# A change to a kernel

A Trainium2 kernel in raw Bass. Each change is traced through the code before it is run; then its result is given, and at the end why.

## The inputs

The reference program's inputs, by name, type and shape:

~~~text
dense_ctx: float32 [2048, 16]
ids: int32 [2048, 32]
tbl_0: float32 [1250, 64]
tbl_1: float32 [1000, 64]
tbl_2: float32 [1250, 64]
tbl_3: float32 [12500, 64]
tbl_4: float32 [1250, 64]
tbl_5: float32 [1250, 64]
tbl_6: float32 [125000, 64]
tbl_7: float32 [125000, 64]
tbl_8: float32 [1250, 64]
tbl_9: float32 [125000, 64]
tbl_10: float32 [1250, 64]
tbl_11: float32 [1250, 64]
tbl_12: float32 [12500, 64]
tbl_13: float32 [1000, 64]
tbl_14: float32 [12500, 64]
tbl_15: float32 [1250, 64]
tbl_16: float32 [12500, 64]
tbl_17: float32 [12500, 64]
tbl_18: float32 [1000, 64]
tbl_19: float32 [12500, 64]
tbl_20: float32 [1250, 64]
tbl_21: float32 [1000, 64]
tbl_22: float32 [1250, 64]
tbl_23: float32 [12500, 64]
tbl_24: float32 [1250, 64]
tbl_25: float32 [1000, 64]
tbl_26: float32 [1250, 64]
tbl_27: float32 [1250, 64]
tbl_28: float32 [1000, 64]
tbl_29: float32 [1250, 64]
tbl_30: float32 [1000, 64]
tbl_31: float32 [1000, 64]
W_top1: float32 [512, 512]
b_top1: float32 [512]
W_top2: float32 [512, 256]
b_top2: float32 [256]
W_top3: float32 [256, 1]
L0_rec_W: float32 [496, 64, 64]
~~~

## The kernel

This version passes the check below. Lines that stand in the diff are not repeated here, as marked.

~~~python
from contextlib import ExitStack
import concourse.bass as bass
import concourse.mybir as mybir
import numpy as np
F32 = mybir.dt.float32
F32R = mybir.dt.float32r
I32 = mybir.dt.int32
ALU = mybir.AluOpType
ACT = mybir.ActivationFunctionType
F, D, P = 32, 64, 128
BATCH, BLK = 2048, 512
# ... lines 12 to 19 stand in the diff
QCH = 16
NCH = NQUAD // QCH
# ... lines 22 to 32 stand in the diff
    i, m = DUOS[d]
    return [pair_index(i, j) if j > i else None for j in (2 * m, 2 * m + 1)]
EMPTY = [d for d in range(NDUO) if halves(d)[0] is None]
def quad_runs(n):
    runs = []
    for c, p in enumerate(h for d in range(4 * n, 4 * n + 4) for h in halves(d)):
        if p is None:
            continue
        if runs and runs[-1][0] + runs[-1][2] == c and runs[-1][1] + runs[-1][2] == p:
            runs[-1][2] += 1
        else:
            runs.append([c, p, 1])
    return [(c * D, p, k) for c, p, k in runs]
def quad_spans(n):
    spans = []
    for c, _, k in quad_runs(n):
        if spans and spans[-1][1] == c:
            spans[-1][1] = c + k * D
        else:
            spans.append([c, c + k * D])
# ... lines 53 to 120 stand in the diff
            def store_z(b, c):
                sp.wait_ge(z_copied, NCH * b + c + 1)
                sp.dma_start(z_dram[b, :, c, :], z_out[:, :]).then_inc(z_stored, 16)
            for n in range(NQUAD):
                if n >= NWRAW:
                    sp.wait_ge(w_ready, n - NWRAW + 1)
# ... lines 127 to 138 stand in the diff
                    lower, upper = halves(d)
                    if lower is None:
                        sp.dma_start(w1_dram[r, c, :].rearrange("(a n) -> a n", n=D), zeros).then_inc(w1_moved, 16)
                        sp.dma_start(w1_dram[r + 1:r + 2, c, :], w_top1[upper:upper + 1, :]).then_inc(w1_moved, 16)
# ... lines 143 to 153 stand in the diff
            nc.gpsimd.memset(pick[:, :], 0.0).then_inc(const_set, 1)
            pool.wait_ge(const_set, 2)
            nc.gpsimd.affine_select(out=ident[:, :], in_=ident[:, :], compare_op=ALU.not_equal, fill=1.0,
                                    base=0, pattern=[[-1, P]], channel_multiplier=1).then_inc(consts, 1)
            pool.wait_ge(consts, 1)
# ... lines 159 to 181 stand in the diff
                body(b)
        @block.scalar
        def _(act):
# ... lines 185 to 250 stand in the diff
                            step = m1 - m0
# ... lines 252 to 389 stand in the diff
                pe.wait_ge(h1_ready, K1 * (b + 1))
                for q in range(K2):
                    n = K2 * b + q
                    if n >= 2:
                        pe.wait_ge(h2_ready, n - 1)
                    for c in range(K1):
                        last = nc.tensor.matmul(h2_ps[:, n % 2, :], w2[:, c, q * P:(q + 1) * P], h1T[:, b % 2, c, :],
                                                start=c == 0, stop=c == K1 - 1)
                    last.then_inc(h2_in_psum, 1)
                pe.wait_ge(h2_ready, K2 * (b + 1))
# ... lines 400 to 433 stand in the diff
    nc = bacc.Bacc("TRN2", target_bir_lowering=False, num_devices=1)
    arrays, tensors = {}, {}
    for name, value in inputs.items():
        a = np.ascontiguousarray(value)
        arrays[f"in_{name}"] = a
        tensors[name] = nc.dram_tensor(f"in_{name}", a.shape, mybir.dt.from_np(a.dtype), kind="ExternalInput").ap()
    tensors["y"] = nc.dram_tensor("out_y", (BATCH, 1), F32, kind="ExternalOutput").ap()
    build(nc, tensors)
    result = run_bass_kernel_spmd(nc, [arrays], core_ids=[0])
    return result.results[0]["out_y"]
~~~

## The check

Each version is built for the chip and then run in the instruction-level simulator with its race detector on. The run must end, and the outputs must be finite and agree with the reference within bounds. A version can fail by a data race, a semaphore race, a deadlock, NaN or inf, wrong values, a read of memory that it has not written, or a refusal by the build. The simulator fills memory that was never written with NaN and refuses most reads of bytes that still belong to an earlier tile.

## Change 1, to the kernel above

~~~diff
--- before.py
+++ after.py
@@ -12,8 +12,10 @@
 NBLK = BATCH // BLK
 TB = BLK // P
 DUO = 2 * D
+NPAIR = F * (F - 1) // 2
+NM = F // 2
 GROUPS = list(range(F - 2, -1, -1))
-DUOS = [(i, m) for i in GROUPS for m in range((i + 1) // 2, F // 2)]
+DUOS = [(i, m) for i in GROUPS for m in sorted(range((i + 1) // 2, NM), reverse=i == 0)]
 NDUO = len(DUOS)
 NUNIT = NDUO // 2
 NQUAD = NDUO // 4
@@ -22,11 +24,15 @@
 NGRP = len(GROUPS)
 FIRST = {i: next(d for d, (g, _) in enumerate(DUOS) if g == i) for i in GROUPS}
 LAST = {i: max(d for d, (g, _) in enumerate(DUOS) if g == i) for i in GROUPS}
-NRAW = 4
+LAST_UNIT = {m: max(d for d, (_, k) in enumerate(DUOS) if k == m) // 2 for m in range(NM)}
+NROWS = 4
 NWRAW = 2
 NPROD = 4
-NLEFT = 2
-LAG = 2
+NLEFT = 3
+NTWICE = 3
+LAG = 4
+W_AHEAD = 3
+W_PART = 4 * QCH
 def pair_index(i, j):
     return i * F - i * (i + 1) // 2 + (j - i - 1)
 def halves(d):
@@ -53,68 +59,136 @@
     return spans
 def z_row(d):
     return d // (4 * QCH), 32 * (d % 4) + 2 * (d // 4 % QCH)
+def twice_slots():
+    slots, place = {}, 0
+    for i in GROUPS:
+        slots[i] = place % NTWICE
+        place += 2 if i in (8, 5) else 1
+    return slots
+SLOT = twice_slots()
+def before_in_ring(slots, order, x):
+    at = order.index(x)
+    for k in range(at - 1, at - 1 - len(order), -1):
+        if slots[order[k]] == slots[x]:
+            return (0 if k >= 0 else -1), order[k]
 def block_steps():
-    steps = [("twin", F // 2 - 1), ("f", F - 2), ("x", F // 2 - 1), ("twin", F // 2 - 2)]
-    n = 0
-    for i in GROUPS:
-        if i > 0:
-            if (i - 1) % 2 == 0:
-                steps.append(("x", (i - 1) // 2))
-            steps.append(("f", i - 1))
-            if (i - 1) % 2 == 0 and i > 1 and i < F - 1:
-                steps.append(("twin", (i - 1) // 2 - 1))
-        for d in range(FIRST[i], LAST[i] + 1):
-            steps.append(("left", d))
-            if d == 4 * n + 3 + LAG:
-                steps.append(("sum", n))
-                n += 1
-    return steps + [("sum", k) for k in range(n, NQUAD)]
+    before = {d: [] for d in range(NDUO)}
+    at_x = {}
+    for i in GROUPS[2:]:
+        _, user = before_in_ring(SLOT, GROUPS, i)
+        at = FIRST[min(i + 2, F - 2)] if user != i + 2 else FIRST[i + 1]
+        if i % 2 == 1:
+            at = max(at, at_x[i // 2] + 8)
+        at = min(at, FIRST[i])
+        before[at].append(("f", i, 0))
+        if i % 2 == 0 and i > 0:
+            at_x[i // 2 - 1] = at
+            before[at].append(("x", i // 2 - 1, 0))
+            before[min(at + 4, FIRST[i - 1])].append(("lo", i // 2 - 1, 0))
+    for at, kind, v in ((4, "x", NM - 1), (6, "lo", NM - 1), (8, "f", F - 2), (8, "x", NM - 2),
+                        (11, "lo", NM - 2), (13, "f", F - 3)):
+        before[FIRST[0] + at].append((kind, v, 1))
+    steps = []
+    for d in range(NDUO):
+        steps += before[d] + [("left", d, 0)]
+        n, rest = divmod(d - 3 - LAG, 4)
+        if rest == 0:
+            steps.append(("sum", n % NQUAD, 0 if n >= 0 else -1))
+    return steps
+PROLOGUE = [("x", NM - 1, 0), ("lo", NM - 1, 0), ("f", F - 2, 0),
+            ("x", NM - 2, 0), ("lo", NM - 2, 0), ("f", F - 3, 0)]
+STEPS = block_steps()
+def steps_of(first, last):
+    steps = [s for s in STEPS if not (first and s[2] < 0) and not (last and s[2] > 0)]
+    if last:
+        steps += [(kind, v, 0) for kind, v, o in STEPS if o < 0]
+    return (PROLOGUE if first else []) + steps
+F_COUNT = {i: F - 1 - i for i in GROUPS}
+X_COUNT = {m: NM - m for m in range(NM)}
 def wait(engine, semaphore, value):
     if not isinstance(value, int) or value > 0:
         engine.wait_ge(semaphore, value)
-STEPS = block_steps()
-F_COUNT = {i: F - 1 - i for i in GROUPS}
-X_COUNT = {m: F // 2 - m for m in range(F // 2)}
-def interactions(nc, ids, tables, w_pair, w_top1, z_dram, w1_dram):
+def over_blocks(engine, body):
+    body(0, True, False)
+    with engine.Fori(1, NBLK - 1) as b:
+        body(b, False, False)
+    body(NBLK - 1, False, True)
+def build(nc, t):
+    H1, H2 = t["W_top2"].shape
+    ND = t["dense_ctx"].shape[1]
+    K1, K2 = H1 // P, H2 // P
+    tables = [t[f"tbl_{f}"] for f in range(F)]
+    w_top1 = t["W_top1"]
+    z_dram = nc.dram_tensor("z_dram", (NBLK, P, NCH, BLK), F32, kind="Internal").ap()
+    w1_dram = nc.dram_tensor("w1_dram", (P, NCH, H1), F32, kind="Internal").ap()
     with ExitStack() as ctx:
         sb = lambda name, shape, dt=F32: ctx.enter_context(nc.sbuf_tensor(name, shape, dt))
         ps = lambda name, shape: ctx.enter_context(nc.psum_tensor(name, shape, F32))
         sem = lambda name: ctx.enter_context(nc.semaphore(name))
-        w_split = sb("w_split", [P, NDUO, DUO], F32R)
+        ident = sb("ident", [P, P])
+        pick = sb("pick", [P, 64])
         w_raw = sb("w_raw", [P, NWRAW, 4 * DUO])
-        xT = sb("xT", [P, F // 2, BLK])
-        x_split = sb("x_split", [P, 2, 2, BLK], F32R)
-        rows = sb("rows", [P, NRAW, TB, 4, D])
+        xT = sb("xT", [P, NM, BLK])
+        x_parts = sb("x_parts", [P, 2, BLK], F32R)
+        x_twice = sb("x_twice", [P, NTWICE, 2, BLK], F32R)
+        rows = sb("rows", [P, NROWS, TB, 2, D])
         prod = sb("prod", [P, NPROD, 2, BLK])
         z_out = sb("z_out", [P, BLK])
         ids_now = sb("ids_now", [P, TB, F], I32)
-        ident = sb("ident", [P, P])
-        pick = sb("pick", [P, 64])
+        with nc.sbuf_tensor("w_split_a", [P, W_PART, DUO], F32R) as w_a, \
+                nc.sbuf_tensor("w_split_b", [P, NDUO - W_PART, DUO], F32R) as w_b:
+            pass
+        w1 = sb("w1", [P, NCH, H1])
+        w2 = sb("w2", [P, K1, H2])
+        w1d = sb("w1d", [ND, H1])
+        w3 = sb("w3", [P, K2])
+        b1 = sb("b1", [P, K1])
+        b2 = sb("b2", [P, K2])
+        dense = sb("dense", [P, BATCH // P, ND])
+        zT = [sb(f"zT{b}", [P, NCH, BLK]) for b in range(NBLK)]
+        h1T = sb("h1T", [P, 2, K1, BLK])
+        h2T = sb("h2T", [P, 2, K2, BLK])
+        denseT = sb("denseT", [ND, BATCH])
+        y_sb = sb("y_sb", [1, BATCH])
+        N_TOP_IN = 7
+        def w_cols(d, a, e):
+            part, d = (w_a, d) if d < W_PART else (w_b, d - W_PART)
+            return part[:, :, :].rearrange("p d c -> p (d c)")[:, DUO * d + a:DUO * d + e]
         left = ps("left", [P, 2 * NLEFT, BLK])
         z_ps = ps("z_ps", [P, BLK])
-        f_ps = ps("f_ps", [P, 2, BLK])
         x_ps = ps("x_ps", [P, BLK])
+        h1_ps, h2_ps, y_ps, d_ps = left[:, 0:2, :], left[:, 2:4, :], left[0:1, 4, :], x_ps[0:ND, :]
         ids_loaded = sem("ids_loaded")
         const_set = sem("const_set")
         consts = sem("consts")
         w_zeroed = sem("w_zeroed")
-        rows_loaded = [sem(f"rows_loaded{r}") for r in range(NRAW)]
+        rows_loaded = [sem(f"rows_loaded{r}") for r in range(NROWS)]
         w_loaded = [sem(f"w_loaded{r}") for r in range(NWRAW)]
         w_hi = sem("w_hi")
         w_ready = sem("w_ready")
         pairs_begun = sem("pairs_begun")
-        twinned = sem("twinned")
-        f_in_psum = sem("f_in_psum")
         x_in_psum = sem("x_in_psum")
-        f_hi = sem("f_hi")
+        x_ready = sem("x_ready")
+        x_hi = sem("x_hi")
+        x_lo = sem("x_lo")
         f_ready = sem("f_ready")
-        x_ready = sem("x_ready")
         left_done = sem("left_done")
         prod_ready = sem("prod_ready")
         sum_done = sem("sum_done")
         z_copied = sem("z_copied")
         z_stored = sem("z_stored")
         w1_moved = sem("w1_moved")
+        top_in = sem("top_in")
+        zT_in = [sem(f"zT_in{b}") for b in range(NBLK)]
+        d_in_psum = sem("d_in_psum")
+        d_ready = sem("d_ready")
+        h1_in_psum = sem("h1_in_psum")
+        h1_ready = sem("h1_ready")
+        h2_in_psum = sem("h2_in_psum")
+        h2_ready = sem("h2_ready")
+        y_in_psum = sem("y_in_psum")
+        y_ready = sem("y_ready")
+        y_out = sem("y_out")
         block = ctx.enter_context(nc.Block())
         @block.sync
         def _(sp):
@@ -127,12 +201,12 @@
                 for c, p, k in quad_runs(n):
                     for half in (0, D):
                         sp.dma_start(w_raw[half:half + D, n % NWRAW, c:c + k * D].rearrange("d (p e) -> d p e", e=D),
-                                     w_pair[p:p + k, :, :].rearrange("p d e -> d p e")).then_inc(w_loaded[n % NWRAW], 16)
+                                     t["L0_rec_W"][p:p + k, :, :].rearrange("p d e -> d p e")).then_inc(w_loaded[n % NWRAW], 16)
                 if n % QCH == 8 and n > QCH:
                     store_z(0, n // QCH - 1)
             store_z(0, NCH - 1)
             sp.wait_ge(w_zeroed, 1)
-            zeros = w_split[0:8, EMPTY[0], 0:D].bitcast(F32)
+            zeros = w_cols(EMPTY[0], 0, D)[0:8, :].bitcast(F32)
             for c in range(NCH):
                 for d in range(4 * QCH * c, 4 * QCH * (c + 1)):
                     _, r = z_row(d)
@@ -143,11 +217,33 @@
                     else:
                         sp.dma_start(w1_dram[r:r + 2, c, :], w_top1[lower:lower + 2, :]).then_inc(w1_moved, 16)
                 store_z(1, c)
-            with sp.Fori(2, NBLK) as b:
+            with sp.Fori(2, NBLK - 1) as b:
                 for c in range(NCH):
                     store_z(b, c)
+            store_z(NBLK - 1, 0)
+            sp.wait_ge(left_done, NDUO * (NBLK - 1) + W_PART)
+            sp.wait_ge(w1_moved, 16 * (NDUO + len(EMPTY)))
+            sp.wait_ge(z_stored, 16 * NCH * (NBLK - 1))
+            sp.dma_start(w1[:, :, :], w1_dram[:, :, :]).then_inc(top_in, 16)
+            sp.dma_start(w2[:, :, :], t["W_top2"].rearrange("(k p) n -> p k n", p=P)).then_inc(top_in, 16)
+            sp.dma_start(w1d[:, :], w_top1[NPAIR:NPAIR + ND, :]).then_inc(top_in, 16)
+            sp.dma_start(dense[:, :, :], t["dense_ctx"].rearrange("(t p) k -> p t k", p=P)).then_inc(top_in, 16)
+            sp.dma_start(b1[:, :], t["b_top1"].rearrange("(k p) -> p k", p=P), allow_slow_non_contiguous=True).then_inc(top_in, 16)
+            sp.dma_start(b2[:, :], t["b_top2"].rearrange("(k p) -> p k", p=P), allow_slow_non_contiguous=True).then_inc(top_in, 16)
+            sp.dma_start(w3[:, :], t["W_top3"].rearrange("(k p) o -> p (k o)", p=P), allow_slow_non_contiguous=True).then_inc(top_in, 16)
+            for b in range(2):
+                sp.dma_start(zT[b][:, :, :], z_dram[b, :, :, :]).then_inc(zT_in[b], 16)
+            for c in range(1, NCH - 1):
+                store_z(NBLK - 1, c)
+            sp.wait_ge(left_done, NDUO * NBLK)
+            for b in range(2, NBLK - 1):
+                sp.dma_start(zT[b][:, :, :], z_dram[b, :, :, :]).then_inc(zT_in[b], 16)
+            store_z(NBLK - 1, NCH - 1)
             sp.wait_ge(z_stored, 16 * NCH * NBLK)
-            sp.wait_ge(w1_moved, 16 * (NDUO + F // 2))
+            sp.dma_start(zT[NBLK - 1][:, :, :], z_dram[NBLK - 1, :, :, :]).then_inc(zT_in[NBLK - 1], 16)
+            sp.wait_ge(y_ready, NBLK)
+            sp.dma_start(t["y"].rearrange("b o -> o b"), y_sb[:, :]).then_inc(y_out, 16)
+            sp.wait_ge(y_out, 16)
         @block.gpsimd
         def _(pool):
             nc.gpsimd.memset(ident[:, :], 0.0).then_inc(const_set, 1)
@@ -159,23 +255,22 @@
             nc.gpsimd.memset(pick[0:D, 30:31], 1.0).then_inc(consts, 1)
             pool.wait_ge(consts, 2)
             nc.gpsimd.memset(pick[D:P, 31:32], 1.0).then_inc(consts, 1)
-            ids_v = ids.rearrange("(t p) f -> p t f", p=P)
+            ids = t["ids"].rearrange("(t p) f -> p t f", p=P)
             def body(b):
-                for r in range(NRAW):
-                    wait(pool, rows_loaded[r], 16 * 2 * TB * (F // 2 // NRAW) * b)
-                pool.dma_start(ids_now[:, :, :], ids_v[:, bass.ds(b * TB, TB), :]).then_inc(ids_loaded, 16)
+                for r in range(NROWS):
+                    wait(pool, rows_loaded[r], 16 * 2 * TB * (NM // NROWS) * b)
+                pool.dma_start(ids_now[:, :, :], ids[:, bass.ds(b * TB, TB), :]).then_inc(ids_loaded, 16)
                 pool.wait_ge(ids_loaded, 16 * b + 16)
-                for s in range(F // 2):
-                    m = F // 2 - 1 - s
-                    r = s % NRAW
-                    before = 2 * (s - NRAW) + 1 if s >= NRAW else 2 * (s - NRAW + F // 2) + 1 - NGRP
-                    wait(pool, f_in_psum, NGRP * b + before)
+                for s in range(NM):
+                    m = NM - 1 - s
+                    r = s % NROWS
+                    wait(pool, x_in_psum, NM * b + s - NROWS + 1)
                     pool.sem_inc(pairs_begun, 1)
                     for f in (2 * m + 1, 2 * m):
-                        for t in range(TB):
+                        for k in range(TB):
                             pool.indirect_dma_start(
-                                rows[:, r, t, 3 * (f % 2), :], None, tables[f],
-                                bass.IndirectOffsetOnAxis(ap=ids_now[:, t, f:f + 1], axis=0),
+                                rows[:, r, k, f % 2, :], None, tables[f],
+                                bass.IndirectOffsetOnAxis(ap=ids_now[:, k, f:f + 1], axis=0),
                             ).then_inc(rows_loaded[r], 16)
             body(0)
             with pool.Fori(1, NBLK) as b:
@@ -185,66 +280,83 @@
             def split_w(n):
                 loads = sum(2 * len(quad_runs(k)) for k in range(n % NWRAW, n + 1, NWRAW))
                 act.wait_ge(w_loaded[n % NWRAW], 16 * loads)
-                flat = w_split[:, 4 * n:4 * n + 4, :].rearrange("p d c -> p (d c)")
                 for a, e in quad_spans(n):
-                    last = nc.scalar.activation(flat[:, a:e], w_raw[:, n % NWRAW, a:e], ACT.Copy)
+                    last = nc.scalar.activation(w_cols(4 * n, a, e), w_raw[:, n % NWRAW, a:e], ACT.Copy)
                 last.then_inc(w_hi, 1)
-            def body(b, with_w):
+            def body(b0, first, final):
                 w_next = 0
-                for kind, v in STEPS:
-                    if with_w and kind == "left" and v % 4 == 0:
-                        while w_next < min(NQUAD, v // 4 + 3):
+                for kind, v, o in steps_of(first, final):
+                    b = b0 + o
+                    if first and kind == "left" and v % 4 == 0:
+                        while w_next < min(NQUAD, v // 4 + W_AHEAD):
                             split_w(w_next)
                             w_next += 1
-                    if kind == "twin":
-                        s = F // 2 - 1 - v
-                        wait(act, rows_loaded[s % NRAW], 16 * 2 * TB * (F // 2 // NRAW * b + s // NRAW + 1))
-                        nc.scalar.activation(rows[:, s % NRAW, :, 1:3, :], rows[:, s % NRAW, :, 0:4:3, :],
-                                             ACT.Copy).then_inc(twinned, 1)
+                    if kind == "x":
+                        wait(act, x_in_psum, NM * b + X_COUNT[v])
+                        wait(act, prod_ready, NUNIT * b - NUNIT + LAST_UNIT[v] + 1)
+                        nc.scalar.activation(xT[:, v, :], x_ps[:, :], ACT.Copy).then_inc(x_ready, 1)
+                        nc.scalar.activation(x_parts[:, 0, :], x_ps[:, :], ACT.Copy).then_inc(x_hi, 1)
                     if kind == "f":
-                        wait(act, f_in_psum, NGRP * b + F_COUNT[v])
-                        wait(act, left_done, NDUO * b + (LAST[v + 2] + 1 if v + 2 in LAST else 0))
-                        nc.scalar.activation(x_split[:, v % 2, 0, :], f_ps[:, v % 2, :], ACT.Copy).then_inc(f_hi, 1)
-                    if kind == "x":
-                        wait(act, x_in_psum, F // 2 * b + X_COUNT[v])
-                        wait(act, prod_ready, NUNIT * b)
-                        nc.scalar.activation(xT[:, v, :], x_ps[:, :], ACT.Copy).then_inc(x_ready, 1)
+                        wait(act, x_lo, NM * b + X_COUNT[v // 2])
+                        ob, user = before_in_ring(SLOT, GROUPS, v)
+                        wait(act, left_done, NDUO * (b + ob) + LAST[user] + 1)
+                        parts = x_parts[D * (v % 2):D * (v % 2) + D, :, :]
+                        nc.scalar.activation(x_twice[0:D, SLOT[v], :, :], parts, ACT.Copy)
+                        nc.scalar.activation(x_twice[D:P, SLOT[v], :, :], parts, ACT.Copy).then_inc(f_ready, 1)
                     if kind == "sum" and v % QCH == QCH - 1:
                         c = v // QCH
                         wait(act, sum_done, NQUAD * b + v + 1)
                         wait(act, z_stored, 16 * (NCH * b + c))
                         nc.scalar.activation(z_out[:, :], z_ps[:, :], ACT.Copy).then_inc(z_copied, 1)
-            body(0, True)
-            with act.Fori(1, NBLK) as b:
-                body(b, False)
+            over_blocks(act, body)
+            for b in range(NBLK):
+                act.wait_ge(d_in_psum, b + 1)
+                nc.scalar.activation(denseT[:, b * BLK:(b + 1) * BLK], d_ps, ACT.Copy).then_inc(d_ready, 1)
+            act.wait_ge(top_in, 16 * N_TOP_IN)
+            for b in range(NBLK):
+                for q in range(K1):
+                    act.wait_ge(h1_in_psum, K1 * b + q + 1)
+                    if b >= 2:
+                        act.wait_ge(h2_in_psum, K2 * (b - 1))
+                    nc.scalar.activation(h1T[:, b % 2, q, :], h1_ps[:, (K1 * b + q) % 2, :], ACT.Relu,
+                                         bias=b1[:, q:q + 1]).then_inc(h1_ready, 1)
+                for q in range(K2):
+                    act.wait_ge(h2_in_psum, K2 * b + q + 1)
+                    if b >= 2:
+                        act.wait_ge(y_in_psum, b - 1)
+                    nc.scalar.activation(h2T[:, b % 2, q, :], h2_ps[:, (K2 * b + q) % 2, :], ACT.Relu,
+                                         bias=b2[:, q:q + 1]).then_inc(h2_ready, 1)
+                act.wait_ge(y_in_psum, b + 1)
+                nc.scalar.activation(y_sb[:, b * BLK:(b + 1) * BLK], y_ps, ACT.Copy).then_inc(y_ready, 1)
         @block.vector
         def _(dve):
             for d in EMPTY:
-                last = nc.vector.memset(w_split[:, d, 0:D].bitcast(F32), 0.0)
+                last = nc.vector.memset(w_cols(d, 0, D).bitcast(F32), 0.0)
             last.then_inc(w_zeroed, 1)
             def split_w(n):
                 dve.wait_ge(w_hi, n + 1)
-                flat = w_split[:, 4 * n:4 * n + 4, :].rearrange("p d c -> p (d c)")
                 for a, e in quad_spans(n):
-                    last = nc.vector.tensor_tensor(flat[D:P, a:e], w_raw[D:P, n % NWRAW, a:e], flat[D:P, a:e], ALU.subtract)
+                    cols = w_cols(4 * n, a, e)[D:P, :]
+                    last = nc.vector.tensor_tensor(cols, w_raw[D:P, n % NWRAW, a:e], cols, ALU.subtract)
                 last.then_inc(w_ready, 1)
-            def body(b, with_w):
+            def body(b0, first, final):
                 w_next = 0
-                for kind, v in STEPS:
-                    if with_w and kind == "left" and v % 4 == 0:
-                        while w_next < min(NQUAD, v // 4 + 3):
+                for kind, v, o in steps_of(first, final):
+                    b = b0 + o
+                    if first and kind == "left" and v % 4 == 0:
+                        while w_next < min(NQUAD, v // 4 + W_AHEAD):
                             split_w(w_next)
                             w_next += 1
-                    if kind == "f":
-                        wait(dve, f_hi, NGRP * b + F_COUNT[v])
-                        nc.vector.tensor_tensor(x_split[:, v % 2, 1, :], f_ps[:, v % 2, :], x_split[:, v % 2, 0, :],
-                                                ALU.subtract).then_inc(f_ready, 1)
+                    if kind == "lo":
+                        wait(dve, x_hi, NM * b + X_COUNT[v])
+                        nc.vector.tensor_tensor(x_parts[:, 1, :], x_ps[:, :], x_parts[:, 0, :],
+                                                ALU.subtract).then_inc(x_lo, 1)
                     if kind == "left" and v % 2 == 1:
                         u = v // 2
                         m0, m1 = DUOS[v - 1][1], DUOS[v][1]
                         wait(dve, left_done, NDUO * b + v + 1)
-                        wait(dve, x_ready, F // 2 * b + X_COUNT[min(m0, m1)])
-                        wait(dve, sum_done, NQUAD * b + max(0, (u - NPROD) // 2 + 1))
+                        wait(dve, x_ready, NM * b + X_COUNT[min(m0, m1)])
+                        wait(dve, sum_done, NQUAD * b + (u - NPROD) // 2 + 1)
                         if m0 == m1:
                             other = xT[:, m0:m0 + 1, :].to_broadcast([P, 2, BLK])
                         else:
@@ -252,138 +364,63 @@
                             other = xT[:, m0:m1 + 1:step, :] if step > 0 else xT[:, m0:m1 - 1 if m1 else None:step, :]
                         nc.vector.tensor_tensor(prod[:, u % NPROD, :, :], left[:, 2 * (u % NLEFT):2 * (u % NLEFT) + 2, :],
                                                 other, ALU.mult).then_inc(prod_ready, 1)
-            body(0, True)
-            with dve.Fori(1, NBLK) as b:
-                body(b, False)
+            over_blocks(dve, body)
         @block.tensor
         def _(pe):
             pe.wait_ge(consts, 3)
-            def body(b):
-                for kind, v in STEPS:
-                    if kind in "fx":
-                        m = v // 2 if kind == "f" else v
-                        r = (F // 2 - 1 - m) % NRAW
-                        wait(pe, twinned, F // 2 * b + F // 2 - m)
-                    if kind == "f":
-                        wait(pe, f_ready, NGRP * b + max(0, F_COUNT[v] - 2))
-                        for t in range(TB):
-                            twice = rows[:, r, t, 2 * (v % 2):2 * (v % 2) + 2, :].rearrange("p f d -> p (f d)")
-                            last = nc.tensor.transpose(f_ps[:, v % 2, t * P:(t + 1) * P], twice, ident[:, :])
-                        last.then_inc(f_in_psum, 1)
+            def body(b0, first, final):
+                for kind, v, o in steps_of(first, final):
+                    b = b0 + o
                     if kind == "x":
-                        wait(pe, x_ready, F // 2 * b + X_COUNT[v] - 1)
-                        for t in range(TB):
-                            both = rows[:, r, t, 1:3, :].rearrange("p f d -> p (f d)")
-                            last = nc.tensor.transpose(x_ps[:, t * P:(t + 1) * P], both, ident[:, :])
+                        s = NM - 1 - v
+                        wait(pe, rows_loaded[s % NROWS], 16 * 2 * TB * (NM // NROWS * b + s // NROWS + 1))
+                        wait(pe, x_ready, NM * b + X_COUNT[v] - 1)
+                        wait(pe, x_lo, NM * b + X_COUNT[v] - 1)
+                        for k in range(TB):
+                            both = rows[:, s % NROWS, k, :, :].rearrange("p f d -> p (f d)")
+                            last = nc.tensor.transpose(x_ps[:, k * P:(k + 1) * P], both, ident[:, :])
                         last.then_inc(x_in_psum, 1)
                     if kind == "left":
                         i, u = DUOS[v][0], v // 2
                         if v == FIRST[i]:
                             wait(pe, f_ready, NGRP * b + F_COUNT[i])
-                        if v % 4 == 0:
+                        if first and v % 4 == 0:
                             pe.wait_ge(w_ready, v // 4 + 1)
                         if v % 2 == 0:
-                            wait(pe, prod_ready, NUNIT * b + max(0, u - NLEFT + 1))
+                            ob, user = before_in_ring([k % NLEFT for k in range(NUNIT)], list(range(NUNIT)), u)
+                            wait(pe, prod_ready, NUNIT * (b + ob) + user + 1)
+                        place = 2 * (u % NLEFT) + v % 2
                         for part in range(2):
-                            last = nc.tensor.matmul(left[:, v % (2 * NLEFT), :], w_split[:, v, :],
-                                                    x_split[:, i % 2, part, :], start=part == 0, stop=part == 1)
+                            last = nc.tensor.matmul(left[:, place, :], w_cols(v, 0, DUO),
+                                                    x_twice[:, SLOT[i], part, :], start=part == 0, stop=part == 1)
                         last.then_inc(left_done, 1)
                     if kind == "sum":
                         wait(pe, prod_ready, NUNIT * b + 2 * v + 2)
                         k = v % QCH
                         if k == 0:
                             wait(pe, z_copied, NCH * b + v // QCH)
-                        for t in range(4):
-                            last = nc.tensor.matmul(z_ps[32 * t:32 * t + 32, :], pick[:, 30 - 2 * k:62 - 2 * k],
-                                                    prod[:, (2 * v + t // 2) % NPROD, t % 2, :],
+                        for q in range(4):
+                            last = nc.tensor.matmul(z_ps[32 * q:32 * q + 32, :], pick[:, 30 - 2 * k:62 - 2 * k],
+                                                    prod[:, (2 * v + q // 2) % NPROD, q % 2, :],
                                                     start=k == 0, stop=k == QCH - 1)
                         last.then_inc(sum_done, 1)
-            body(0)
-            with pe.Fori(1, NBLK) as b:
-                body(b)
-def top(nc, z_dram, w1_dram, dense, w_top1, b_top1, w_top2, b_top2, w_top3, y):
-    H1, H2 = w_top2.shape
-    ND = dense.shape[1]
-    K1, K2 = H1 // P, H2 // P
-    NPAIR = w_top1.shape[0] - ND
-    with ExitStack() as ctx:
-        sb = lambda name, shape, dt=F32: ctx.enter_context(nc.sbuf_tensor(name, shape, dt))
-        ps = lambda name, shape: ctx.enter_context(nc.psum_tensor(name, shape, F32))
-        sem = lambda name: ctx.enter_context(nc.semaphore(name))
-        w1 = sb("w1", [P, NCH, H1])
-        w1d = sb("w1d", [ND, H1])
-        w2 = sb("w2", [P, K1, H2])
-        w3 = sb("w3", [P, K2])
-        b1 = sb("b1", [P, K1])
-        b2 = sb("b2", [P, K2])
-        ident2 = sb("ident2", [P, P])
-        zT = sb("zT", [P, NBLK, NCH, BLK])
-        dense_sb = sb("dense_sb", [P, BATCH // P, ND])
-        denseT = sb("denseT", [ND, BATCH])
-        h1T = sb("h1T", [P, 2, K1, BLK])
-        h2T = sb("h2T", [P, 2, K2, BLK])
-        y_sb = sb("y_sb", [1, BATCH])
-        d_ps = ps("d_ps", [ND, BLK])
-        h1_ps = ps("h1_ps", [P, 2, BLK])
-        h2_ps = ps("h2_ps", [P, 2, BLK])
-        y_ps = ps("y_ps", [1, BLK])
-        w_in = sem("w_in")
-        z_in = [sem(f"z_in{b}") for b in range(NBLK)]
-        dense_in = sem("dense_in")
-        id_zero = sem("id_zero")
-        id_set = sem("id_set")
-        d_in_psum = sem("d_in_psum")
-        d_ready = sem("d_ready")
-        h1_in_psum = sem("h1_in_psum")
-        h1_ready = sem("h1_ready")
-        h2_in_psum = sem("h2_in_psum")
-        h2_ready = sem("h2_ready")
-        y_in_psum = sem("y_in_psum")
-        y_ready = sem("y_ready")
-        y_out = sem("y_out")
-        N_W = 6
-        block = ctx.enter_context(nc.Block())
-        @block.sync
-        def _(sp):
-            sp.dma_start(dense_sb[:, :, :], dense.rearrange("(t p) k -> p t k", p=P)).then_inc(dense_in, 16)
-            sp.dma_start(zT[:, 0, :, :], z_dram[0, :, :, :]).then_inc(z_in[0], 16)
-            sp.dma_start(w1[:, :, :], w1_dram[:, :, :]).then_inc(w_in, 16)
-            sp.dma_start(w1d[:, :], w_top1[NPAIR:NPAIR + ND, :]).then_inc(w_in, 16)
-            sp.dma_start(b1[:, :], b_top1.rearrange("(k p) -> p k", p=P), allow_slow_non_contiguous=True).then_inc(w_in, 16)
-            sp.dma_start(b2[:, :], b_top2.rearrange("(k p) -> p k", p=P), allow_slow_non_contiguous=True).then_inc(w_in, 16)
-            sp.dma_start(w3[:, :], w_top3.rearrange("(k p) o -> p (k o)", p=P), allow_slow_non_contiguous=True).then_inc(w_in, 16)
-            sp.dma_start(w2[:, :, :], w_top2.rearrange("(k p) n -> p k n", p=P)).then_inc(w_in, 16)
-            for b in range(1, NBLK):
-                sp.dma_start(zT[:, b, :, :], z_dram[b, :, :, :]).then_inc(z_in[b], 16)
-            sp.wait_ge(y_ready, NBLK)
-            sp.dma_start(y.rearrange("b o -> o b"), y_sb[:, :]).then_inc(y_out, 16)
-            sp.wait_ge(y_out, 16)
-        @block.gpsimd
-        def _(pool):
-            nc.gpsimd.memset(ident2[:, :], 0.0).then_inc(id_zero, 1)
-            pool.wait_ge(id_zero, 1)
-            nc.gpsimd.affine_select(out=ident2[:, :], in_=ident2[:, :], compare_op=ALU.not_equal, fill=1.0,
-                                    base=0, pattern=[[-1, P]], channel_multiplier=1).then_inc(id_set, 1)
-        @block.tensor
-        def _(pe):
-            pe.wait_ge(id_set, 1)
-            pe.wait_ge(dense_in, 16)
+            over_blocks(pe, body)
+            pe.wait_ge(top_in, 16 * N_TOP_IN)
             for b in range(NBLK):
                 if b:
                     pe.wait_ge(d_ready, b)
-                for t in range(TB):
-                    last = nc.tensor.transpose(d_ps[:, t * P:(t + 1) * P], dense_sb[:, TB * b + t, :], ident2[:, :])
+                for k in range(TB):
+                    last = nc.tensor.transpose(d_ps[:, k * P:(k + 1) * P], dense[:, TB * b + k, :], ident[:, :])
                 last.then_inc(d_in_psum, 1)
-            pe.wait_ge(w_in, 16 * N_W)
             pe.wait_ge(d_ready, NBLK)
             for b in range(NBLK):
-                pe.wait_ge(z_in[b], 16)
+                pe.wait_ge(zT_in[b], 16)
                 for q in range(K1):
                     n = K1 * b + q
                     if n >= 2:
                         pe.wait_ge(h1_ready, n - 1)
                     for c in range(NCH):
-                        nc.tensor.matmul(h1_ps[:, n % 2, :], w1[:, c, q * P:(q + 1) * P], zT[:, b, c, :],
+                        nc.tensor.matmul(h1_ps[:, n % 2, :], w1[:, c, q * P:(q + 1) * P], zT[b][:, c, :],
                                          start=c == 0, stop=False)
                     nc.tensor.matmul(h1_ps[:, n % 2, :], w1d[:, q * P:(q + 1) * P], denseT[:, b * BLK:(b + 1) * BLK],
                                      start=False, stop=True).then_inc(h1_in_psum, 1)
@@ -400,34 +437,8 @@
                 if b:
                     pe.wait_ge(y_ready, b)
                 for c in range(K2):
-                    last = nc.tensor.matmul(y_ps[:, :], w3[:, c:c + 1], h2T[:, b % 2, c, :], start=c == 0, stop=c == K2 - 1)
+                    last = nc.tensor.matmul(y_ps, w3[:, c:c + 1], h2T[:, b % 2, c, :], start=c == 0, stop=c == K2 - 1)
                 last.then_inc(y_in_psum, 1)
-        @block.scalar
-        def _(act):
-            for b in range(NBLK):
-                act.wait_ge(d_in_psum, b + 1)
-                nc.scalar.activation(denseT[:, b * BLK:(b + 1) * BLK], d_ps[:, :], ACT.Copy).then_inc(d_ready, 1)
-            act.wait_ge(w_in, 16 * N_W)
-            for b in range(NBLK):
-                for q in range(K1):
-                    act.wait_ge(h1_in_psum, K1 * b + q + 1)
-                    if b >= 2:
-                        act.wait_ge(h2_in_psum, K2 * (b - 1))
-                    nc.scalar.activation(h1T[:, b % 2, q, :], h1_ps[:, (K1 * b + q) % 2, :], ACT.Relu,
-                                         bias=b1[:, q:q + 1]).then_inc(h1_ready, 1)
-                for q in range(K2):
-                    act.wait_ge(h2_in_psum, K2 * b + q + 1)
-                    if b >= 2:
-                        act.wait_ge(y_in_psum, b - 1)
-                    nc.scalar.activation(h2T[:, b % 2, q, :], h2_ps[:, (K2 * b + q) % 2, :], ACT.Relu,
-                                         bias=b2[:, q:q + 1]).then_inc(h2_ready, 1)
-                act.wait_ge(y_in_psum, b + 1)
-                nc.scalar.activation(y_sb[:, b * BLK:(b + 1) * BLK], y_ps[:, :], ACT.Copy).then_inc(y_ready, 1)
-def build(nc, t):
-    z_dram = nc.dram_tensor("z_dram", (NBLK, P, NCH, BLK), F32, kind="Internal").ap()
-    w1_dram = nc.dram_tensor("w1_dram", (P, NCH, t["W_top1"].shape[1]), F32, kind="Internal").ap()
-    interactions(nc, t["ids"], [t[f"tbl_{f}"] for f in range(F)], t["L0_rec_W"], t["W_top1"], z_dram, w1_dram)
-    top(nc, z_dram, w1_dram, t["dense_ctx"], t["W_top1"], t["b_top1"], t["W_top2"], t["b_top2"], t["W_top3"], t["y"])
 def kernel(**inputs):
     import concourse.bacc as bacc
     from concourse.bass_utils import run_bass_kernel_spmd
~~~

### Trace

1. The hunks, in order.
 - Constants: the i==0 group is reversed, `NLEFT` 2→3, `NTWICE=3`, `LAG` 2→4, `W_AHEAD`, `W_PART=64`.
 - Schedule: `twice_slots`, `before_in_ring`, a software-pipelined `block_steps`, `PROLOGUE`, `steps_of`, `over_blocks`.
 - Allocation: both functions merge. `w_a`/`w_b` are released at once, so w1, w2, dense, zT and the rest overlay them. PSUM is left (6 banks), z_ps, x_ps. Top outputs alias left and x_ps.
 - sync: top loads move into the tail of the last block.
 - gpsimd: rows hold two features, freed by `x_in_psum`.
 - scalar, vector, tensor: x goes to x_parts hi/lo, then is copied twice into `x_twice`; top follows.

2. Counts. Group i has m from (i+1)//2 to 15: i=30 gives 1, i=29 gives 1, 28 and 27 give 2, down to 2 and 1 with 15, and 0 with 16. NDUO = 2(1+…+15)+16 = 256. NUNIT=128, NQUAD=64, NCH=4, NGRP=31, NBLK=4, TB=4. EMPTY is halves(d)[0] None: even i, j=2m=i, so 16 of them (i=0,2,…,30). `16 * (NDUO + len(EMPTY))` equals the old NDUO + F//2.

3. PSUM: 6+1+1 = 8 banks of 2 KiB, exactly full. h1 uses left 0-1, h2 left 2-3, y left 4, d x_ps. It fits.

4. SBUF bytes per partition. ident 512, pick 256, w_raw 2·512·4=4096, xT 16·2048=32768, x_parts 4096, x_twice 12288, rows 4·4·2·64·4=8192, prod 4·4096=16384, z_out 2048, ids_now 512: total 81152. w_a is 64·128·4=32768 and w_b 192·512=98304, together 131072. The sum is 212224. The usable figure is about 208 KiB, about 212,800, so about 600 bytes remain. Overlay: zT 4·8192=32768, w1 16·H1, w2 K1·H2·4, h1T 2·K1·2048, h2T 2·K2·2048, denseT 8192, y_sb 8192, dense 16·ND·4, w1d 4·H1. With H1=512, H2=256: 8192+4096+2048+small+~1 KiB+32768+16384+8192+8192+8192 ≈ 89 KiB, under 131072. Small [P,K] tiles do not matter there. The space closes.

5. Overlay order. With those sizes w1, w2, w1d, w3, b1, b2, dense come first: 8192+4096+2048+small+16·ND·4 ≈ 15 KiB, then zT0 and zT1 8192 each: about 31 KiB. Is that within w_a's 32768? At ND=16: w1 8192, w2 4096, w1d 2048, w3 8, b1 16, b2 8, dense 1024 = 15392; plus 16384 = 31776. It fits under 32768. sync waits `left_done ≥ NDUO*3 + W_PART`, so duos 0-63 of the last block are finished, and w_a is dead. zT2 straddles to about 40000 and is loaded after `left_done ≥ NDUO*NBLK`. The choice of two early zT matches the size arithmetic. The zero source for w1_dram, `w_cols(EMPTY[0],...)`, sits in w_a (EMPTY[0]=0); `w1_moved` is waited before the loads. Closed.

6. SLOT: place goes 30→0, 29→1, 28→2, 27→0, … +1 each down to 8; place of i is 30-i, so 8 at 22→1; then +2: 7 at 24→0, 6 at 25→1, 5 at 26→2; then 4 at 28→1, 3→2, 2→0, 1→1, 0 at 32→2. Next block's 30→0, 29→1. Predecessors: 0's slot 2 was last used by 3; 1's slot 1 by 4; 2's slot 0 by 7; 4's slot 1 by 6; 3's slot 2 by 5; 7's slot 0 by 9 (place 21→0); 6's slot 1 by 8; 5's slot 2 by 10 (place 20).
 In the next block 30 follows 2, 29 follows 1, and 28 (slot 2) follows 0.

7. Placement deadlock check. "f" for i waits `left_done` through LAST[user]; `at` is FIRST[i+2] when user≠i+2, else FIRST[i+1]. For user i+3, LAST[i+3] precedes FIRST[i+2]. For i=4, user 6=i+2: at=FIRST[5]. For 6, user 8: FIRST[7]. For 7, user 9=i+2: FIRST[8]. For i=5 user 10; i=3 user 5: at FIRST[4]. i=2 user 7, i=1 user 4: FIRST[3], then max with at_x[0]+8. i=28: GROUPS[2], user is (-1, 0), ≠30, at FIRST[30]=0; the wait is NDUO(b-1)+256, satisfied by preceding block. Good: every scalar wait names duos earlier in the tensor stream.

8. x, lo and f order. For even i, x(i/2-1) is at `at`, lo up to 4 later and no later than FIRST[i-1], and f(i-1) at ≥ at_x+8, clipped to FIRST[i-1]. Does f come after lo? i=28: x(13) at 0, lo(13) at min(4, FIRST[27]=4)=4; f(27): at=FIRST[29]=1, max(8), min FIRST[27]=4 →4, appended after lo. f(26): user 29, at FIRST[28]=2, x(12) at 2, lo at min(6,FIRST[25]=9)=6; f(25): FIRST[27]=4, max 10, min 9→9. lo(12) at 6 before it. f(26) needs X 13: lo(13) comes at step 4, yet f(26) is at 2.

9. Question: does f(26) at step 2 wait on x_lo for lo(13), placed at 4? `wait(act, x_lo, NM*b + X_COUNT[13])`. Scalar blocks at its step 2; x(12) follows. DVE runs lo(13) at its step 4, after products of left 1 and 3. PE: f(26) is nothing to PE; x(12) on PE waits `x_lo` ≥ X_COUNT[12]-1 = 3, which includes lo(13), so PE stalls in step 2 before left 2. DVE at step 3 (left v=3) waits `left_done` ≥ 4. lo(13) on DVE comes after this. Is 4 really before lo? `before[min(at+4, FIRST[i-1])]`, with `x` of i=28 at 0: FIRST[27].

10. Recount of FIRST and m: i=30: x index i//2-1=14, which is PROLOGUE; GROUPS[2:] starts with 28, whose x is m=13, feature pair 26, 27. So f(27), f(26) need x(13); i=28 uses m=14 (in PROLOGUE). f(28) is fine. f(26) needs X_COUNT[13]=3.
 FIRST: 30→0, 29→1, 28→2 (two duos: m=14, 15), 27→4 (m=14, 15), 26→6.
 f(26): `min(i+2, F-2)`=28, `FIRST[28]`=2; at=min(2, FIRST[26]=6)=2. i=26 even, so no max is taken with at_x. So ("f",26) is in before[2], ("lo",13) in before[4].

11.  11. The order in each stream at block 0 is therefore: prologue; f28, x13, left 0; left 1; f26, x12, left 2; left 3; lo13, f27, left 4. (f28 and x13 sit at 0: 28's slot 2 goes back to group 0, which differs from 30, so `at=FIRST[30]`=0.) Step 9's labels hold: x(12) is duo 2's step, lo(13) is duo 4's.

12. Does the prologue reach that point? x15, x14: PE waits `x_ready` 0 and 1 and `x_lo` 0 and 1; DVE gives lo15 and lo14. f30 and f29 have negative `left_done` values and skip. f28 needs `x_lo` 2, held. PE's x13 needs `x_ready` 2 and `x_lo` 2, held, and scalar's x13 has `prod_ready` at NUNIT·(-1)+LAST_UNIT[13]+1 ≤ 0, skipped. The rows loads for s=0..3 need only `x_in_psum` ≤ 0. Left 0 needs `f_ready` 1 and `w_ready` 1, supplied by split_w(0). Left 1 needs `f_ready` 2, supplied. All proceeds, with `x_lo`=2 and `left_done`=2.

13. PE next meets x(12): `wait(pe, x_lo, NM * b + X_COUNT[v] - 1)` with X_COUNT[12]=4, value 3. The third increment is lo(13) on DVE. DVE's stream before it has left 1 (left_done 2, available) and left 3: `wait(dve, left_done, NDUO * b + v + 1)` = 4. Lefts 2 and 3 come after x(12) in PE's stream. PE waits for DVE's lo(13); DVE waits for PE's left 3. No other engine increments `x_lo` or `left_done`. Scalar is also parked at f(26), on `x_lo` ≥ 3. The cycle is closed on every schedule.

14. Related, further on: f(24) at duo 6 precedes f(25) at 9 (at_x[12]+8=10, clipped to 9), while PE's `f_ready` count for 25 is 6, reached by f(24). Group 25 could read a slot still being written, a possible data race. It lies after the stop in step 13.

15. Remaining places, briefly. Removing the barrier between two Blocks is covered by `left_done`, `w1_moved` and `top_in`. h1 writing left 0-1 waits `zT_in`, whose last load follows `z_stored`, though block 0 of top needs only zT0, loaded early; PE itself issued all last-block work, and the final sum's `prod_ready` wait shows the left reads done.

16. Weighing: space, banks and overlay hold on the printed lines. The `f`/`lo` order in the small early groups is the fault met first, in the first block after two duos, and is certain; the data race of step 14 is only possible and later. The forecast is a deadlock.

Verdict before the run: it deadlocks (chance of passing: 6 in 100).

### Result

The version failed with a data race.

~~~text
RaceCondition: Single-core race (core 0)
WRITE(x_parts) without proper synchronization with prior op READ(x_parts) which is Activation instruction #4, but this WRITE is only synchronized with Activation instructions through #2.
Prior Instruction I-1533 : ACT Activation out=[dt.float32r@x_twice_set+196608:[[3072, 64], [1, 1024]]] in=[dt.float32r@x_parts_set:[[1024, 64], [1, 1024]], 0, 1, 0] func=ActivationFunctionType.Copy  update:S[f_ready]++1
Current Instruction I-1536 : ACT Activation out=[dt.float32r@x_parts_set:[[1024, 128], [1, 512]]] in=[dt.float32@x_ps_set:[[512, 128], [1, 512]], 0, 1, 0] func=ActivationFunctionType.Copy  update:S[x_hi]++1
~~~

## Trying a fix

The WRITE, I-1536, is the `x_hi` copy into `x_parts` for `("x", 14, 0)`. The READ, I-1533, is the second copy of `f(30)` into `x_twice`, slot 0. Recounted in `PROLOGUE`: x(15) is Activation #1 and #2, f(30) #3 and #4. The write follows x(15)'s chain through `x_lo`, which reaches only #2. The new `x` branch never waits for the `f` copies of the previous pair. It has to wait for `f_ready` through group 2v+2 there, where the overwrite happens; DVE's `lo` then inherits that order through `x_hi`. This wait also needs both `f` copies placed before the next `x`. `block_steps` breaks that for 26/27, 24/25 and 22/23; for x(12) it is the cycle of step 13. The placements must not go backwards.

~~~diff
--- before.py
+++ after.py
@@ -75,4 +75,5 @@
     before = {d: [] for d in range(NDUO)}
     at_x = {}
+    placed = 0
     for i in GROUPS[2:]:
         _, user = before_in_ring(SLOT, GROUPS, i)
@@ -80,5 +81,5 @@
         if i % 2 == 1:
             at = max(at, at_x[i // 2] + 8)
-        at = min(at, FIRST[i])
+        at = placed = min(max(at, placed), FIRST[i])
         before[at].append(("f", i, 0))
         if i % 2 == 0 and i > 0:
@@ -295,4 +296,5 @@
                         wait(act, x_in_psum, NM * b + X_COUNT[v])
                         wait(act, prod_ready, NUNIT * b - NUNIT + LAST_UNIT[v] + 1)
+                        wait(act, f_ready, NGRP * b + F_COUNT.get(2 * v + 2, 0))
                         nc.scalar.activation(xT[:, v, :], x_ps[:, :], ACT.Copy).then_inc(x_ready, 1)
                         nc.scalar.activation(x_parts[:, 0, :], x_ps[:, :], ACT.Copy).then_inc(x_hi, 1)
~~~

Each `x` now waits for the last reader of `x_parts`: count 0 for x(15), 1 for x(14), 3 for x(13), all issued earlier on scalar. Duo positions become f(27), f(26), x(12) at 4, f(25), f(24), x(11) at 9 and f(23), f(22), x(10) at 16, each after its `lo`. No placement passes `FIRST[i]` and none goes backwards, so slots and `f_ready` counts agree. The overlay in the tail is the main remaining risk; passing is more likely than not. Chance of passing: 80 in 100.

The patched version passed the check.

The run confirms that the three edits together pass; no run tested the wait or the `placed` bound alone, and the patched version was not run on a chip. The patch cures the fault by a real chain from the `f` copies to the rewrite. It gives up some overlap: the `xT` copy, which leaves `x_parts` alone, waits too, and fourteen `f` or `x` steps, from f(26) to f(17) and from x(12) to x(8), come at later duos, as do lo(12) to lo(8). The printed lines show no further place to mend.

## Why change 1 failed

The message itself gives the rule for ScalarE: the check wants an ordering chain even from a read to a later write on the same engine. Before the change no such pair existed here: scalar wrote `x_split` but never read it, its readers were vector and tensor, and the `left_done` wait ordered the rewrite behind them.

The Trainium skill's PSUM page calls ScalarE's queue strict FIFO. The run was in the simulator, so it does not show whether this pair would do harm on a chip.

The trace in hindsight. Step 12 went wrong. It walked the prologue for semaphore values only ("All proceeds") and never asked who still reads `x_parts` when x(14) rewrites it.

The cycle of steps 9 to 13 recounts correctly. By the code it would hang, but it lies behind the prologue, so the race came first; the hang itself was not run. Step 16 was false in calling it "the fault met first", and the verdict of a deadlock followed from that. Step 4 also has a slip that changes nothing: its overlay terms add to 89,088 bytes, about 87 KiB and not 89.

Step 14's order, f(24) at 6 before f(25) at 9, also recounts. A further fault went unseen in the trace: x(12) at 2 rewrites `x_parts` before f(27) at 4 reads it.

By the printed lines the patched version has none of these: lo(13), f(27), f(26), x(12) all stand at duo 4, in that order, and `placed` never decreases.

To carry over. When a change makes one engine both read and later rewrite the same bytes of a buffer, trace from each rewrite's waits back to the last read's increment, starting with the prologue, before ranking later deadlocks.
